# A change to a kernel

A Trainium2 kernel in raw Bass. Each change is traced through the code before it is run; then its result is given, and at the end why.

## The inputs

From the reference program:

~~~python
kernel_name = 'mk_decoder_postln_d2_seqx_r8_5334b3'
~~~

The reference program's inputs, by name, type and shape:

~~~text
x: float32 [16, 128, 256]
ctx_2048: float32 [16, 128, 256]
L0_attn_W: float32 [512, 256]
L0_attn_b: float32 [512]
L0_xattn_ssm_kernel: float32 [16, 256]
L0_xattn_D: float32 [16]
L0_ffn_select_weight: float32 [8, 256, 8]
L0_ffn_select_mean_diff: float32 [8, 256]
L0_ffn_imp_center: float32 [8]
L0_ffn_imp_slope: float32 [8]
L0_ffn_lora_update: float32 [8, 256, 8]
L0_ffn_lora_degen: float32 [8, 256, 8]
L0_ffn_bias_w: float32 [8, 256]
L0_ffn_debias_w: float32 [8, 256]
L1_attn_Wq: float32 [256, 256]
L1_attn_Wk: float32 [64, 256]
L1_attn_Wv: float32 [64, 256]
L1_attn_Wo: float32 [256, 256]
L1_xattn_ln_w: float32 [256]
L1_xattn_ln_b: float32 [256]
L1_xattn_wq: float32 [2048, 256]
L1_xattn_wq_scale: float32 []
L1_xattn_q_in_scale: float32 [256]
L1_xattn_wqx: float32 [2048, 256]
L1_xattn_wqx_scale: float32 []
L1_xattn_qx_in_scale: float32 [256]
L1_xattn_wk: float32 [1024, 256]
L1_xattn_wk_scale: float32 []
L1_xattn_k_in_scale: float32 [256]
L1_xattn_wv: float32 [1024, 256]
L1_xattn_wv_scale: float32 []
L1_xattn_v_in_scale: float32 [256]
L1_xattn_w_kv_x: float32 [2048, 256]
L1_xattn_qln_w: float32 [128]
L1_xattn_qln_b: float32 [128]
L1_xattn_kln_w: float32 [128]
L1_xattn_kln_b: float32 [128]
L1_xattn_qxln_w: float32 [128]
L1_xattn_qxln_b: float32 [128]
L1_xattn_kxln_w: float32 [128]
L1_xattn_kxln_b: float32 [128]
L1_xattn_wproj: float32 [256, 4096]
L1_xattn_proj_w_scale: float32 []
L1_xattn_proj_in_scale: float32 []
L1_xattn_proj_smooth: float32 [4096]
L1_ffn_w_gate: float32 [256, 8]
L1_ffn_w1: float32 [8, 256, 512]
L1_ffn_w3: float32 [8, 256, 512]
L1_ffn_w2: float32 [8, 512, 256]
~~~

## The kernel

This version passes the check below. Parts that the changes do not touch are left out, as marked.

~~~python
import numpy as np
import concourse.bass as bass
from concourse import mybir
from contextlib import ExitStack
F32, F32R, BF16 = mybir.dt.float32, mybir.dt.float32r, mybir.dt.bfloat16
I32, U16 = mybir.dt.int32, mybir.dt.uint16
ACT = mybir.ActivationFunctionType
ALU = mybir.AluOpType
AX = mybir.AxisListType
B, S, C = 16, 128, 256
P = 128
CB = C // P
TOK = B * S
# ... lines 14 to 17 left out
CH, CD = 16, 8
NE0, NS0 = 8, 8
SEL, UPD = NE0 * NS0, NE0 * NS0
FW = SEL + UPD + NE0
HQ, HKV, HD = 16, 4, 16
G, D = 8, 128
UW = 4 * D
# ... lines 25 to 29 left out
E, I = 8, 512
# ... lines 31 to 46 left out
        self.eng, self.sem, self.base, self.n, self.i, self.per = eng, sem, 0, 0, None, 0
# ... lines 48 to 85 left out
def build(nc, io, stop=99):
    ctx = ExitStack()
    with ctx:
        held = []
        def sem(name):
            held.append(nc.alloc_semaphore(name=name))
            return held[-1]
# ... lines 93 to 97 left out
        def sbuf(c, name, shape, dt):
            return c.enter_context(nc.sbuf_tensor(name, shape, dt))
        X = sbuf(ctx, "X", [P, B, C], F32)
        XT = sbuf(ctx, "XT", [P, CB, TOK], F32)
        small = sbuf(ctx, "small", [P, NSMALL], F32)
        ident = sbuf(ctx, "ident", [P, P], F32)
# ... lines 104 to 145 left out
def norm_layer(tag, nc, io, sem, sbuf, X, XT, small, ident, ps, col, cols, from_channels=False,
# ... lines 147 to 149 left out
    ctx = ExitStack()
    HB = B // 2
    with ctx:
        st = stats if stats is not None else sbuf(ctx, tag + "_st", [P, B, 6], F32)
        total, diff, var, rstd, shift, power = (sbuf(ctx, f"{tag}_m{k}", [P, B], F32) for k in range(6))
        s_tok = sem(tag + "_tok")
        s_var = sem(tag + "_var")
        s_rstd = sem(tag + "_rstd")
# ... lines 158 to 162 left out
        s_cst = sem(tag + "_cst")
# ... lines 164 to 172 left out
        with nc.Block() as block:
# ... lines 174 to 191 left out
            def _(pe):
# ... lines 193 to 211 left out
                if back:
                    for tg in range(NTG):
                        half, odd = tg // 2, tg % 2
# ... lines 215 to 229 left out
            def _(act):
                def evacuate(tg):
                    for k in range(CB):
                        act.wait_ge(s_back, tg * 2 + k + 1)
                        out, bank = XT[:, k, tg * W512:(tg + 1) * W512], ps[tg * 2 + k][:, :]
                        if affine:
                            ins = act.activation(out, bank, ACT.Identity, bias=col(affine[1], k), scale=col(affine[0], k))
                        else:
                            ins = act.activation(out, bank, ACT.Copy)
# ... lines 239 to 259 left out
            def _(dve):
                link = Links(dve, s_link)
                def statistics(half):
                    if through:
                        dve.wait_ge(d_in[half], 16)
                    if stats is None:
                        for b in range(half * HB, half * HB + HB):
                            if from_channels and b % 2 == 0:
                                dve.wait_ge(s_tok, b // 2 + 1)
                            ins = dve.bn_stats(st[:, b, :], tile(b))
# ... lines 270 to 293 left out
    ctx = ExitStack()
# ... lines 295 to 360 left out
def conv_layer(ct, d_c, nc, io, sem, sbuf, X, XT, small, ident, ps, col, cols):
    ctx = ExitStack()
    with ctx:
# ... lines 364 to 366 left out
        kv = sbuf(ctx, "kv", [P, 2, CB, W512], F32)
        prod = sbuf(ctx, "prod", [P, CB, W512], F32)
        d_t = [sem(f"b_dt{k}") for k in range(4)]
        s_rev, s_tz, s_kv, s_mm, s_prod, s_red, s_add = (sem("b_" + n) for n in
                                                        ("rev", "tz", "kv", "mm", "prod", "red", "add"))
        HB = B // 2
# ... lines 373 to 377 left out
        with nc.Block() as block:
# ... lines 379 to 388 left out
            def _(pool):
# ... lines 390 to 394 left out
                def products(u):
                    if u.before(2):
                        pool.wait_ge(s_mm, u.n - 1)
                    half = (u.g % 2) * HB
                    for k in range(CB):
                        c = ct_v[:, k, half:half + HB, bass.ds(head(u) * CD, CD)]
                        ins = pool.tensor_tensor(kv[:, u.g % 2, k, :].rearrange("p (b j i) -> p b j i", j=CD, i=CD),
# ... lines 402 to 419 left out
            def _(dve):
# ... lines 421 to 427 left out
                def queries(u):
                    dve.wait_ge(s_mm, u.n + 1)
                    half = (u.g % 2) * HB
# ... lines 431 to 446 left out
def routed_layer(nc, io, sem, sbuf, X, XT, small, ident, ps, col, cols):
    ctx = ExitStack()
    with ctx:
# ... lines 450 to 453 left out
        cst = sbuf(ctx, "cst", [P, FW], F32)
        ones = sbuf(ctx, "c_ones", [P, P], F32)
        prio = sbuf(ctx, "prio", [P, NE0], F32)
        u_ = sbuf(ctx, "u_", [P, B, SEL + UPD], F32)
# ... lines 458 to 460 left out
        sc = sbuf(ctx, "sc", [P, B, NE0], F32)
# ... lines 462 to 471 left out
        s_one, s_pr, s_cm, s_cst, s_mm, s_u, s_z, s_ex, s_mk, s_t, s_te, s_o, s_x, s_link = (
# ... lines 473 to 475 left out
        with nc.Block() as block:
# ... lines 477 to 488 left out
            def _(pool):
                pool.memset(ones[:, :], 1.0)
                for n in range(NE0):
                    ins = pool.memset(prio[:, n:n + 1], float(NE0 - n))
# ... lines 493 to 526 left out
            def _(act):
                for b in range(B):
                    ins = act.activation(sq[:, b, :], X[:, b, :], ACT.Square, accum_out=xx[:, b:b + 1])
# ... lines 530 to 537 left out
            def _(dve):
# ... lines 539 to 552 left out
                for q in range(B // 2):
# ... lines 554 to 557 left out
                    ins = dve.tensor_copy(xm[:, 2 * q:2 * q + 2, :], bank[:, :, SEL + UPD:FW])
# ... lines 559 to 584 left out
                for h in range(2):
                    bs = slice(h * 8, h * 8 + 8)
                    ins = dve.tensor_tensor(mk[:, bs, 0:UPD].rearrange("p b (n s) -> p b n s", s=NS0),
# ... lines 588 to 596 left out
def causal_layer(row_stats, quant, nc, io, sem, sbuf, X, XT, small, ident, ps, col, cols):
    ctx = ExitStack()
    with ctx:
        QB = HQ // HKV
# ... lines 601 to 608 left out
        qt = sbuf(ctx, "qt_", [P, 2, QB * P], F32)
        kd = sbuf(ctx, "kd", [P, 2, HKV, P], F32)
        v = sbuf(ctx, "d_v", [P, 2, HKV, HD + 1], F32)
        neg = sbuf(ctx, "neg", [P, 2, HKV], F32)
        sb_ = sbuf(ctx, "sb_", [P, 2, HKV, P], F32)
        pt = sbuf(ctx, "pt_", [P, 2, HKV, P], F32)
        rec = sbuf(ctx, "rec", [P, QB, HKV], F32)
# ... lines 616 to 620 left out
        (s_cst, s_xs, s_mm, s_q, s_k, s_s, s_mx, s_sub, s_ex, s_tp, s_cp, s_c, s_rc, s_cn, s_ct, s_cc, s_o, s_x) = (
            sem("d_" + n) for n in ("cst", "xs", "mm", "q", "k", "s", "mx", "sub", "ex", "tp", "cp", "c", "rc", "cn",
                                    "ct", "cc", "o", "x"))
        bQ, bK, bS, bT, bC, bF = ps[0], ps[1], ps[2:4], ps[4:6], ps[6], ps[7]
        PEEL = 2
        PER = 2 * QB
        def batch(u):
            return u.b * 2 + u.g // QB
        with nc.Block() as block:
# ... lines 630 to 653 left out
            def _(pe):
# ... lines 655 to 676 left out
                def scores(u):
# ... lines 678 to 722 left out
            def _(act):
# ... lines 724 to 730 left out
                def queries(u):
# ... lines 732 to 738 left out
                def exps(u):
# ... lines 740 to 748 left out
                def context(u):
# ... lines 750 to 752 left out
                    act.wait_ge(s_o, batch(u) + 1)
                    act.activation(cxt[:, :, :], bF[:, 0:C].rearrange("p (k s) -> p k s", k=CB),
                                   ACT.Copy).then_inc(s_cc, 1)
# ... lines 756 to 766 left out
            def _(dve):
                dve.sem_inc(s_x, 1)
                quant.constants(dve, col, cols).then_inc(s_const, 1)
                dve.wait_ge(s_const, 1)
                dve.wait_ge(s_cst, 4)
# ... lines 772 to 783 left out
                def maxima(u):
                    dve.wait_ge(s_s, u.n + 1)
                    bank = bS[u.g % 2][:, :].rearrange("p (h k) -> p h k", h=HKV)
                    dve.tensor_reduce(neg[:, u.g % 2, :], bank, AX.X, ALU.max).then_inc(s_mx, 1)
                    dve.wait_ge(s_mx, u.n + 1)
                    if u.before(2):
                        dve.wait_ge(s_tp, u.n - 1)
                    dve.tensor_tensor(sb_[:, u.g % 2, :, :], bank,
                                      neg[:, u.g % 2, :].unsqueeze(2).to_broadcast([P, HKV, P]),
                                      ALU.subtract).then_inc(s_sub, 1)
                def normal(u):
# ... lines 795 to 799 left out
                    dve.reciprocal(rec[:, :, :], c[:, :, :, HD]).then_inc(s_rc, 1)
# ... lines 801 to 806 left out
                def residual(u):
# ... lines 808 to 810 left out
                    dve.wait_ge(s_o, b + 2)
                    x = X[:, bass.ds(b, 1), :].rearrange("p a c -> p (a c)")
                    dve.tensor_tensor(x, x, bF[:, C:2 * C], ALU.add).then_inc(s_x, 1)
                def statistics(u):
                    if u.g % QB == QB - 1:
                        b = batch(u)
                        dve.wait_ge(s_x, b + 2)
# ... lines 818 to 825 left out
                dve.wait_ge(s_x, B + 1)
class Weights:
# ... lines 828 to 855 left out
    def scale(self, act, w, i):
# ... lines 857 to 862 left out
        for a, z, j in parts:
            ins = act.activation(raw[:, a:z], raw[:, a:z], ACT.Copy, scale=self.quant.fold[:, j, k:k + 1])
        if parts:
            ins.then_inc(self.s_scl, 1)
        else:
            act.sem_inc(self.s_scl, 1)
    def sums(self, dve, w, i):
# ... lines 870 to 874 left out
        dve.tensor_reduce(mean, self.raw(w, i)[:, 0:heads * D].rearrange("p (h d) -> p h d", d=D), AX.X, ALU.add
                          ).then_inc(self.s_sum, 1)
        dve.wait_ge(self.s_sum, self.count(w, i))
        dve.tensor_scalar(mean, mean, -1.0 / D, None, ALU.mult).then_inc(self.s_avg, 1)
    def centre(self, dve, w, i):
        heads = self.heads(w, i)
        dve.wait_ge(self.s_avg, self.count(w, i))
        hd = self.raw(w, i)[:, 0:heads * D].rearrange("p (h d) -> p h d", d=D)
        dve.tensor_tensor(hd, hd, self.mean[:, 0:heads].unsqueeze(2).to_broadcast([P, heads, D]), ALU.add
                          ).then_inc(self.s_ctr, 1)
    def high(self, act, w, i):
        act.wait_ge(self.s_ctr, self.count(w, i))
        act.activation(self.quant.whi[:, w % 2, i // CB, i % CB, :], self.raw(w, i), ACT.Copy).then_inc(self.s_hi, 1)
    def low(self, pool, w, i):
        pool.wait_ge(self.s_hi, self.count(w, i))
        pool.tensor_tensor(self.quant.wlo[:, w % 2, i // CB, i % CB, :], self.raw(w, i),
                           self.quant.whi[:, w % 2, i // CB, i % CB, :].bitcast(F32), ALU.subtract).then_inc(self.s_lo, 1)
    def rows_high(self, act, w, i):
        act.wait_ge(self.d_p, 16 * (w - self.first) + 16)
        act.activation(self.quant.phi[:, w % 2, i, :, :], self.raw_rows(w, i), ACT.Copy).then_inc(self.s_phi, 1)
    def rows_low(self, pool, w, i):
        pool.wait_ge(self.s_phi, self.count(w, i, 2))
        pool.tensor_tensor(self.quant.plo[:, w % 2, i, :, :], self.raw_rows(w, i),
                           self.quant.phi[:, w % 2, i, :, :].bitcast(F32), ALU.subtract).then_inc(self.s_plo, 1)
class Quant:
    def __init__(self, ctx, sbuf):
        self.whi = sbuf(ctx, "whi", [P, 2, 2, CB, UW], F32R)
        self.wlo = sbuf(ctx, "wlo", [P, 2, 2, CB, UW], F32R)
# ... lines 903 to 909 left out
    def constants(self, dve, col, cols):
# ... lines 911 to 915 left out
        for h, names in enumerate((("qw", "qb", "kw", "kb"), ("qxw", "qxb", "kxw", "kxb"))):
            for j, name in enumerate(names):
                k = (float(D) ** -0.5 if j < 2 else 1.0) * (1.0 if j % 2 else float(D) ** 0.5)
                ins = dve.tensor_scalar(self.aff[:, h, j:j + 1], col(name), k, None, ALU.mult)
        return ins
# ... lines 921 to 923 left out
    ctx = ExitStack()
# ... lines 925 to 932 left out
def round_codes(ctx, xq, quant, nc, io, sem, sbuf, X, XT, small, ident, ps, col, cols):
# ... lines 934 to 938 left out
    p2 = sbuf(ctx, "p20", [P, 2, TOK], BF16)
# ... lines 940 to 942 left out
    s_y, s_clamp, s_power, s_magic, s_signs, s_z, s_acted, s_copied = (
        sem("e_" + n) for n in ("y", "clamp", "power", "magic", "signs", "z", "acted", "copied"))
# ... lines 945 to 948 left out
    with nc.Block() as block:
# ... lines 950 to 958 left out
        def _(pe):
            pe.wait_ge(s_signs, 4)
            for n in range(N):
                for q in range(TILES):
# ... lines 963 to 970 left out
                    pe.matmul(bank(n, q), minus[:, :], m[:, n % 2, at], start=False, stop=True).then_inc(s_z, 1)
        @block.scalar
        def _(act):
            def scaled(n):
                if n >= 3:
                    act.wait_ge(s_z, (n - 2) * TILES)
                act.activation(y[:, n % 3, :], XT[:, n % CB, :], ACT.Copy,
                               scale=quant.inv[:, n // CB, n % CB:n % CB + 1]).then_inc(s_y, 1)
            scaled(0)
            scaled(1)
            for n in range(N):
                if n + 2 < N:
                    scaled(n + 2)
                for q in range(BY_ACT):
                    act.wait_ge(s_z, n * TILES + q + 1)
                    act.activation(code(n, q), bank(n, q), ACT.Copy).then_inc(s_acted, 1)
            act.wait_ge(s_acted, N * BY_ACT)
        @block.vector
        def _(dve):
            halves = [slice(h * HALF, (h + 1) * HALF) for h in range(2)]
            def round_up(n):
                dve.wait_ge(s_y, n + 1)
                for h in halves:
                    dve.tensor_scalar(y[:, n % 3, h], y[:, n % 3, h], FP8_MAX, -FP8_MAX, ALU.min, ALU.max).then_inc(s_clamp, 1)
                for i, h in enumerate(halves):
                    dve.wait_ge(s_clamp, 2 * n + i + 1)
                    dve.tensor_scalar(p2[:, n % 2, h].bitcast(U16), y[:, n % 3, h].bitcast(U16), 0x7F80, None,
                                      ALU.bitwise_and).then_inc(s_power, 1)
                if n >= 2:
                    dve.wait_ge(s_z, (n - 1) * TILES)
                for i, h in enumerate(halves):
                    dve.wait_ge(s_power, 2 * n + i + 1)
                    dve.tensor_scalar(m[:, n % 2, h], p2[:, n % 2, h], FP8_MIN_NORMAL, ROUND, ALU.max, ALU.mult
                                      ).then_inc(s_magic, 1)
            def copied(n):
                for q in range(BY_ACT, TILES):
                    dve.wait_ge(s_z, n * TILES + q + 1)
# ... lines 1008 to 1014 left out
class Pair:
    def __init__(self, n):
        self.n, self.w, self.b = n, n // B, n % B
        self.cross, self.p = divmod(self.w, PAIRS)
        self.slot, self.par, self.place = self.w % 2, n % 2, n % 4
def in_steps(stages):
    units = 2 * PAIRS * B
    for step in range(units + max(lag for _, lag in stages)):
        for stage, lag in stages:
            if 0 <= step - lag < units:
                stage(Pair(step - lag))
def attention(xq, row_stats, quant, nc, io, sem, sbuf, X, XT, small, ident, ps, col, cols):
    ctx = ExitStack()
    QW = 2 * D
    HEADS = 4
    UNITS = 2 * PAIRS * B
    SELF = PAIRS * B
    KEYS, VALUES, CROSS = 1, 2, 3
    CHI, CLO = 0, 1
    invsm, aff, pscale = quant.invsm, quant.aff, quant.pscale
    whi, wlo, phi, plo = quant.whi, quant.wlo, quant.phi, quant.plo
    with ctx:
        weights = Weights("aw_", quant, 1, io, sem, sbuf, ctx)
        raw = sbuf(ctx, "raw_context", [P, 2, CB, S], F32)
        stat = sbuf(ctx, "stat", [P, 2, 18], F32)
# ... lines 1040 to 1050 stand in the diff
        tot = sbuf(ctx, "tot", [P, 2, HEADS], F32)
        rec = sbuf(ctx, "rec_", [P, 2, HEADS], F32)
        y = sbuf(ctx, "y", [P, 2, HEADS * S], BF16)
        m = sbuf(ctx, "m", [P, 2, HEADS * S], BF16)
        t = sbuf(ctx, "t", [P, 2, HEADS * S], F32)
# ... lines 1056 to 1064 stand in the diff
        def context(u, after):
            b = u.n - (SELF - B) - after
            return b if 0 <= b < B else None
        def piece(u, first, every, count):
            i, off = divmod(u.b - first, every)
            return i if u.w + 1 < 2 * PAIRS and off == 0 and 0 <= i < count else None
        with nc.Block() as block:
            @block.sync
            def _(sp):
                def load_weights(u):
                    if piece(u, 1, 1, 1) is not None:
                        weights.load(sp, u.w + 1)
                        weights.load_rows(sp, u.w + 1)
                def load_context(u):
                    b = context(u, 1)
                    if b is None:
                        return
                    if b >= 2:
                        sp.wait_ge(s_clo, b - 1)
                    sp.dma_start(raw[:, b % 2, :, :], io["ctxT"].rearrange("(k p) n -> p k n", p=P)[
                        :, :, b * S:(b + 1) * S]).then_inc(d_c[b % 2], 16)
# ... lines 1086 to 1092 stand in the diff
                    if u.w and u.b == 0:
                        pe.wait_ge(weights.s_lo, weights.count(u.w, CB - 1))
                    x = columns(CROSS if u.cross else 0, u.b)
                    for k in range(CB):
                        pe.matmul(bQ[:, :], x[:, k, :], whi[:, u.slot, 0, k, :], start=(k == 0), stop=False)
                        mm = pe.matmul(bQ[:, :], x[:, k, :], wlo[:, u.slot, 0, k, :], start=False, stop=(k == CB - 1))
                    mm.then_inc(s_q, 1)
# ... lines 1100 to 1105 stand in the diff
                        if u.p == 0:
                            pe.wait_ge(s_clo, u.b + 1)
                        hi, lo = columns(CHI, u.b), columns(CLO, u.b)
                        for k in range(CB):
                            pe.matmul(bKV[:, :], hi[:, k, :], whi[:, u.slot, 1, k, :], start=(k == 0), stop=False)
                            pe.matmul(bKV[:, :], hi[:, k, :], wlo[:, u.slot, 1, k, :], start=False, stop=False)
                            mm = pe.matmul(bKV[:, :], lo[:, k, :], whi[:, u.slot, 1, k, :], start=False, stop=(k == CB - 1))
                    else:
                        for a, e, j in ((0, QW, KEYS), (QW, UW, VALUES)):
                            x = columns(j, u.b)
                            for k in range(CB):
                                pe.matmul(bKV[:, a:e], x[:, k, :], whi[:, u.slot, 1, k, a:e], start=(k == 0), stop=False)
                                mm = pe.matmul(bKV[:, a:e], x[:, k, :], wlo[:, u.slot, 1, k, a:e], start=False,
                                               stop=(k == CB - 1))
                    mm.then_inc(s_kv, 1)
                def turn_q(u):
                    pe.wait_ge(s_qn, u.n + 1)
                    if u.n >= 1:
                        pe.wait_ge(s_qt, u.n)
                    for h in range(HEADS):
                        mm = pe.transpose(bTQ[:, h * S:(h + 1) * S], qn[:, u.par, h, :], ident[:, :])
                    mm.then_inc(s_tq, 1)
                def turn_k(u):
                    pe.wait_ge(s_kvn, u.n + 1)
# ... lines 1130 to 1136 stand in the diff
                    pe.wait_ge(s_kt, u.n + 1)
                    if u.n >= 1:
                        pe.wait_ge(s_ex, u.n)
                    for h in range(HEADS):
                        mm = pe.matmul(bS[:, h * S:(h + 1) * S], qkt[:, u.par, h, :], qkt[:, u.par, HEADS + h // 2, :],
                                       start=True, stop=True)
                    mm.then_inc(s_sc, 1)
# ... lines 1144 to 1160 stand in the diff
                    if u.n >= 1:
                        pe.wait_ge(s_x, u.n)
                    if u.w and u.b == 0:
                        pe.wait_ge(weights.s_plo, weights.count(u.w, 1, 2))
                    for h in range(HEADS):
                        for part in (phi, plo):
# ... lines 1167 to 1173 stand in the diff
                def context_high(u):
                    b = context(u, 3)
                    if b is None:
                        return
                    act.wait_ge(d_c[b % 2], 16 * (b // 2) + 16)
                    act.wait_ge(s_kv, SELF - B + b + 1)
                    act.activation(columns(CHI, b), raw[:, b % 2, :, :], ACT.Copy).then_inc(s_chi, 1)
                def prepare(u):
                    i = piece(u, 3, 1, PIECES)
                    if i is not None:
                        weights.scale(act, u.w + 1, i)
                    i = piece(u, 7, 2, PIECES)
                    if i is not None:
                        if u.w:
                            act.wait_ge(s_kv, u.w * B)
                        weights.high(act, u.w + 1, i)
                    i = piece(u, 10, 2, 2)
                    if i is not None:
                        if u.w:
                            act.wait_ge(s_w, u.w * B)
                        weights.rows_high(act, u.w + 1, i)
                def turned_q(u):
                    act.wait_ge(s_tq, u.n + 1)
                    if u.n >= 2:
                        act.wait_ge(s_sc, u.n - 1)
                    a = aff[:, u.cross, :]
                    act.activation(qkt[:, u.par, 0:HEADS, :], bTQ[:, :].rearrange("p (h s) -> p h s", h=HEADS),
                                   ACT.Identity, bias=a[:, 1:2], scale=a[:, 0:1]).then_inc(s_qt, 1)
                def turned_k(u):
                    act.wait_ge(s_tk, u.n + 1)
                    if u.n >= 2:
                        act.wait_ge(s_sc, u.n - 1)
# ... lines 1206 to 1211 stand in the diff
                        act.wait_ge(s_tp, u.n - 1)
                    for h in range(HEADS):
                        ins = act.activation(pr[:, u.par, h, :], bS[:, h * S:(h + 1) * S], ACT.Exp,
                                             bias=neg[:, u.par, h:h + 1], accum_out=tot[:, u.par, h:h + 1])
                    ins.then_inc(s_ex, 1)
                def turned_p(u):
# ... lines 1218 to 1224 stand in the diff
                        act.wait_ge(s_t, u.n - 1)
                    for h in range(HEADS):
                        head = HEADS * u.w + h
# ... lines 1228 to 1240 stand in the diff
                        return
                    pool.wait_ge(s_chi, b + 1)
                    pool.tensor_tensor(columns(CLO, b), raw[:, b % 2, :, :], columns(CHI, b).bitcast(F32),
                                       ALU.subtract).then_inc(s_clo, 1)
                def prepare(u):
                    i = piece(u, 7, 2, PIECES)
                    if i is not None:
                        if u.w:
                            pool.wait_ge(s_kv, u.w * B)
                        weights.low(pool, u.w + 1, i)
                    i = piece(u, 10, 2, 2)
                    if i is not None:
                        if u.w:
                            pool.wait_ge(s_w, u.w * B)
                        weights.rows_low(pool, u.w + 1, i)
                def deviation(u):
                    pool.wait_ge(s_stat, u.n + 1)
                    v = var[:, u.par, :]
                    pool.tensor_tensor(v, stat[:, u.par, 2:18:3], deps[:, :], ALU.add).then_inc(s_var, 1)
                    pool.wait_ge(s_var, u.n + 1)
# ... lines 1261 to 1267 stand in the diff
                                       rec[:, u.par, :].unsqueeze(2).to_broadcast([P, HEADS, S]), ALU.mult).then_inc(s_pn, 1)
                def rounded(u):
                    pool.wait_ge(s_t, u.n + 1)
# ... lines 1271 to 1280 stand in the diff
                        dve.wait_ge(s_var, u.n - 1)
                    for h in range(2):
                        two = bQ[:, h * QW:(h + 1) * QW].rearrange("p (h d) -> p d h", h=2)
                        dve.bn_stats(stat[:, u.par, 6 * h:6 * h + 6], two)
                def key_statistics(u):
                    dve.wait_ge(s_kv, u.n + 1)
                    two = bKV[:, 0:QW].rearrange("p (h d) -> p d h", h=2)
                    dve.bn_stats(stat[:, u.par, 12:18], two).then_inc(s_stat, 1)
                def apply_q(u):
                    dve.wait_ge(s_rstd, u.n + 1)
                    if u.n >= 2:
# ... lines 1292 to 1303 stand in the diff
                        dve.wait_ge(s_ex, u.n - 1)
                    dve.tensor_reduce(neg[:, u.par, :], bS[:, :].rearrange("p (h s) -> p h s", h=HEADS),
                                      AX.X, ALU.max, negate=True).then_inc(s_neg, 1)
                def reciprocals(u):
                    dve.wait_ge(s_ex, u.n + 1)
                    if u.n >= 2:
                        dve.wait_ge(s_pn, u.n - 1)
                    dve.reciprocal(rec[:, u.par, :], tot[:, u.par, :]).then_inc(s_rec, 1)
                def clamp(u):
                    dve.wait_ge(s_y, u.n + 1)
                    dve.tensor_scalar(y[:, u.par, :], y[:, u.par, :], FP8_MAX, -FP8_MAX, ALU.min, ALU.max).then_inc(s_yc, 1)
                def power(u):
                    dve.wait_ge(s_yc, u.n + 1)
                    if u.n >= 2:
                        dve.wait_ge(s_z, u.n - 1)
                    dve.tensor_scalar(m[:, u.par, :].bitcast(U16), y[:, u.par, :].bitcast(U16), 0x7F80, None,
                                      ALU.bitwise_and).then_inc(s_p2, 1)
                def magic(u):
                    dve.wait_ge(s_p2, u.n + 1)
                    dve.tensor_scalar(m[:, u.par, :], m[:, u.par, :], FP8_MIN_NORMAL, ROUND, ALU.max, ALU.mult).then_inc(s_m, 1)
                def rounding(u):
                    dve.wait_ge(s_m, u.n + 1)
                    dve.tensor_tensor(t[:, u.par, :], y[:, u.par, :], m[:, u.par, :], ALU.add).then_inc(s_t, 1)
                def residual(u):
                    dve.wait_ge(s_w, u.n + 1)
                    dve.scalar_tensor_tensor(X[:, u.b, :], bW[:, 0:C], pscale[:, 0:1], X[:, u.b, :], ALU.mult, ALU.add
                                             ).then_inc(s_x, 1)
                    if u.w == 2 * PAIRS - 1:
                        dve.wait_ge(s_x, u.n + 1)
                        dve.bn_stats(row_stats[:, u.b, :], X[:, u.b, :])
                def prepare(u):
                    i = piece(u, 5, 2, PIECES)
                    if i is not None:
                        weights.sums(dve, u.w + 1, i)
# ... lines 1338 to 1345 stand in the diff
        self.gate = sbuf(ctx, "moe_gate", [P, CB, E], F32)
        self.low = sbuf(ctx, "w_low", [P, 2, E, 2 * I], F32R)
        self.high = sbuf(ctx, "w_high", [P, 2, E, 2 * I], F32R)
        self.w2 = sbuf(ctx, "w2", [P, E, 2 * I], F32)
        self.up_loaded = nc.alloc_semaphore(name="experts_up_loaded")
        self.w2_loaded = nc.alloc_semaphore(name="experts_w2_loaded")
    def load_up(self, sp, io, experts):
        for e in experts:
            for i, name in enumerate(("w1", "w3")):
# ... lines 1355 to 1362 left out
def moe_layer(experts, nc, io, sem, sbuf, X, XT, small, ident, ps, col, cols):
    ctx = ExitStack()
# ... lines 1365 to 1369 left out
    with ctx:
        spare = XT[:, :, :].rearrange("p k n -> p (k n)")
        HB = B // 2
        taken = HB * ROW
        xrow = [spare[:, 0:taken].rearrange("p (b c) -> p b c", b=HB),
                sbuf(ctx, "f_xrow", [P, HB, ROW], F32)[:, :, :]]
        buf = []
        for n, inner in ((B, E),) * 7 + ((E, B), (1, E * B), (1, P), (1, P), (NT + 1, E)):
            buf.append(spare[:, taken:taken + n * inner].rearrange("p (b e) -> p b e", e=inner))
            taken += n * inner
        lg, ex, p_, one, two, mask, pos, count, all_ones, tri, ones, past = buf
        all_ones, tri, ones = all_ones[:, 0, :], tri[:, 0, :], ones[:, 0, :]
        h, ht = (spare[:, i * 2 * I:(i + 1) * 2 * I].rearrange("p (b c) -> p b c", b=2) for i in range(2))
# ... lines 1383 to 1404 left out
        (s_hi, s_lo, s_xh, s_cst, s_row, s_xrow, s_th, s_d, s_ex, s_mask, s_cnt, s_rows, s_own, s_xt, s_xe, s_up, s_si, s_mu, s_ht,
         s_he, s_y, s_wr, s_wt, s_ye, s_go, s_link) = (sem("f_" + n) for n in (
             "hi", "lo", "xh", "cst", "row", "xrow", "th", "d", "ex", "mask", "cnt", "rows", "own", "xt", "xe", "up", "si", "mu",
             "ht", "he", "y", "wr", "wt", "ye", "go", "link"))
        bX, bU, bH, bY = ps[0], (ps[1:3], ps[3:5]), ps[5], ps[6:8]
        PER, PEEL = 3, 2
        TURN_X, UP, DOWN, ADD = 2, 3, 4, 5
        def slot(u):
            return u.b_par * PER + u.g
        with nc.Block() as block:
# ... lines 1415 to 1428 left out
            def _(pe):
                pe.wait_ge(s_cst, 4)
# ... lines 1431 to 1444 left out
                def turn_x(u):
# ... lines 1446 to 1448 left out
                    for k in range(CB):
                        mm = pe.transpose(bX[:, k * P:(k + 1) * P], xin[:, slot(u), k * P:(k + 1) * P], ident[:, :])
# ... lines 1451 to 1465 left out
                def turn_h(u):
# ... lines 1467 to 1469 left out
                    for j in range(IB):
                        mm = pe.transpose(bH[:, j * P:(j + 1) * P], h[:, slot(u) % 2, j * P:(j + 1) * P], ident[:, :])
                    mm.then_inc(s_ht, 1)
                def down(u):
                    place = (u.g + DOWN) % PER
                    if u.peeled and u.n == NT - 1 and place == 0:
                        place = PER
# ... lines 1477 to 1479 left out
                    for j in range(IB):
                        mm = pe.matmul(bY[slot(u) % 2][:, 0:C], ht[:, slot(u) % 2, j * P:(j + 1) * P],
                                       w2[:, bass.ds(expert[place], 1), j * C:(j + 1) * C], start=(j == 0), stop=(j == IB - 1))
                    mm.then_inc(s_y, 1)
                skewed(pe, NT // PER, PER, [(load_experts, UP), (turn_h, DOWN), (turn_x, TURN_X), (up, UP), (down, DOWN)], PEEL)
            @block.scalar
            def _(act):
# ... lines 1487 to 1489 left out
                act.activation(ex[:, :, :], p_[:, :, :], ACT.Exp, scale=SOFTCAP).then_inc(s_ex, 1)
                for b in range(B):
                    act.activation(xrow[b // HB][:, b % HB, 0:C], X[:, b, :], ACT.Copy).then_inc(s_xrow, 1)
                act.wait_ge(d_init, 16)
                act.wait_ge(experts.up_loaded, 16 * 2 * E)
                for e in range(0, E, PIECE):
                    for i in range(2):
                        act.activation(high[:, i, e:e + PIECE, :], low[:, i, e:e + PIECE, :].bitcast(F32), ACT.Copy
                                       ).then_inc(s_hi, 1)
                def turned_x(u):
# ... lines 1500 to 1502 left out
                    act.activation(xhi[:, slot(u) % 2, :], bX[:, 0:C], ACT.Copy).then_inc(s_xh, 1)
# ... lines 1504 to 1508 left out
                def turned_h(u):
                    act.wait_ge(s_ht, u.n + 1)
                    if u.before(2):
                        act.wait_ge(s_y, u.n - 1)
                    act.activation(ht[:, slot(u) % 2, :], bH[:, :], ACT.Copy).then_inc(s_he, 1)
                skewed(act, NT // PER, PER, [(turned_h, DOWN), (turned_x, TURN_X), (silu, UP)], PEEL)
            @block.gpsimd
            def _(pool):
# ... lines 1517 to 1522 left out
                for n in range(E):
                    ins = pool.memset(prio[:, n:n + 1], float(E - n))
                ins.then_inc(s_cst, 1)
                pool.memset(ones[:, :], 1.0).then_inc(s_cst, 1)
                pool.memset(tri[:, :], 1.0).then_inc(s_cst, 1)
                pool.wait_ge(s_cst, 3)
                pool.affine_select(out=tri[:, :], in_=tri[:, :], compare_op=ALU.is_ge, fill=0.0,
                                   base=-1, pattern=[[1, P]], channel_multiplier=-1).then_inc(s_cst, 1)
# ... lines 1531 to 1551 left out
            def _(dve):
# ... lines 1553 to 1558 left out
                dve.wait_ge(s_cst, 1)
                dve.wait_ge(s_row, 2)
                link(dve.tensor_reduce(mx[:, :], lg[:, :, :], AX.X, ALU.max))
                dve.tensor_tensor(p_[:, :, :], lg[:, :, :], over(mx[:, :]), ALU.subtract).then_inc(s_d, 1)
                dve.wait_ge(s_ex, 1)
# ... lines 1564 to 1575 left out
                dve.tensor_tensor(mask[:, :, :], one[:, :, :], two[:, :, :], ALU.add).then_inc(s_mask, 1)
# ... lines 1577 to 1607 left out
                for e in range(0, E, PIECE):
                    for i in range(2):
                        dve.wait_ge(s_hi, e // PIECE * 2 + i + 1)
                        dve.tensor_tensor(low[:, i, e:e + PIECE, :], low[:, i, e:e + PIECE, :].bitcast(F32),
                                          high[:, i, e:e + PIECE, :].bitcast(F32), ALU.subtract).then_inc(s_lo, 1)
# ... lines 1613 to 1631 left out
                def result(u):
                    dve.wait_ge(s_wt, u.n + 1)
                    dve.wait_ge(s_y, u.n + 1)
# ... lines 1635 to 1639 left out
def _launch_arrays(i):
# ... lines 1641 to 1654 left out
    ctx = a["ctx_2048"].reshape(TOK, C)
# ... lines 1656 to 1664 left out
    QB, PAD = HQ // HKV, P // HKV
# ... lines 1666 to 1674 left out
    kv = a[n + "w_kv_x"].reshape(2, G * D, C)
# ... lines 1676 to 1695 left out
~~~

## The check

Each version is built for the chip and then run in the instruction-level simulator with its race detector on. The run must end, and the outputs must be finite and agree with the reference within bounds. A version can fail by a data race, a semaphore race, a deadlock, NaN or inf, wrong values, a read of memory that it has not written, or a refusal by the build. The simulator fills memory that was never written with NaN and refuses most reads of bytes that still belong to an earlier tile.

## Change 1, to the kernel above

~~~diff
--- before.py
+++ after.py
@@ -1040,11 +1040,14 @@
         var = sbuf(ctx, "var", [P, 2, 6], F32)
         half = sbuf(ctx, "half", [P, 6], F32)
         deps = sbuf(ctx, "deps", [P, 6], F32)
-        rstd = sbuf(ctx, "rstd", [P, 2, 8], F32)
+        rstd = sbuf(ctx, "rstd", [P, 2, 6], F32)
         spare = XT[:, :, :].rearrange("p k n -> p (k n)")
         qn = spare[:, 0:2 * UW].rearrange("p (i h d) -> p i h d", i=2, h=HEADS)
-        kvn = spare[:, 2 * UW:6 * UW].rearrange("p (i h d) -> p i h d", i=4, h=HEADS)
-        pt = spare[:, 6 * UW:8 * UW].rearrange("p (i n) -> p i n", i=2)
+        kn = spare[:, 2 * UW:3 * UW].rearrange("p (i h d) -> p i h d", i=2, h=2)
+        vhi = sbuf(ctx, "vhi", [P, 4, 2, D], F32R)
+        vlo = sbuf(ctx, "vlo", [P, 4, 2, D], F32R)
+        pthi = sbuf(ctx, "pthi", [P, 2, HEADS * S], F32R)
+        ptlo = sbuf(ctx, "ptlo", [P, 2, HEADS * S], F32R)
         qkt = sbuf(ctx, "qkt", [P, 2, HEADS + 2, S], F32)
         neg = sbuf(ctx, "neg_", [P, 2, HEADS], F32)
         pr = sbuf(ctx, "pr_", [P, 2, HEADS, S], F32)
@@ -1056,9 +1059,9 @@
         z = sbuf(ctx, "z", [P, 2, HEADS * S], F32R)
         d_c = [sem(f"u_dc{k}") for k in range(2)]
         names = ("cst", "chi", "clo", "q", "kv", "stat", "var", "rstd", "qn", "kvn", "tq", "tk", "qt", "kt", "sc", "neg",
-                 "ex", "rec", "pn", "tp", "pt", "o", "y", "yc", "p2", "m", "t", "z", "w", "x")
+                 "ex", "rec", "pn", "tp", "pt", "ptl", "vh", "vl", "o", "y", "yc", "p2", "m", "t", "z", "w", "x")
         (s_cst, s_chi, s_clo, s_q, s_kv, s_stat, s_var, s_rstd, s_qn, s_kvn, s_tq, s_tk, s_qt, s_kt, s_sc, s_neg,
-         s_ex, s_rec, s_pn, s_tp, s_pt, s_o, s_y, s_yc, s_p2, s_m, s_t, s_z, s_w, s_x) = (sem(f"u_{n}") for n in names)
+         s_ex, s_rec, s_pn, s_tp, s_pt, s_ptl, s_vh, s_vl, s_o, s_y, s_yc, s_p2, s_m, s_t, s_z, s_w, s_x) = (sem(f"u_{n}") for n in names)
         bQ, bKV, bTQ, bTK, bS, bR, bO, bW = ps
         def columns(j, b):
             return xq[:, j, :, b * S:(b + 1) * S]
@@ -1086,7 +1089,7 @@
                 in_steps([(load_weights, 0), (load_context, 0)])
             @block.tensor
             def _(pe):
-                pe.wait_ge(s_cst, 3)
+                pe.wait_ge(s_cst, 2)
                 def queries(u):
                     if u.n >= 1:
                         pe.wait_ge(s_qn, u.n)
@@ -1100,6 +1103,7 @@
                 def keys_values(u):
                     if u.n >= 1:
                         pe.wait_ge(s_kvn, u.n)
+                        pe.wait_ge(s_vl, u.n)
                     if u.w and u.b == 0:
                         pe.wait_ge(weights.s_lo, weights.count(u.w, PIECES - 1))
                     if u.cross:
@@ -1130,7 +1134,7 @@
                     if u.n >= 1:
                         pe.wait_ge(s_kt, u.n)
                     for h in range(2):
-                        mm = pe.transpose(bTK[:, h * S:(h + 1) * S], kvn[:, u.place, h, :], ident[:, :])
+                        mm = pe.transpose(bTK[:, h * S:(h + 1) * S], kn[:, u.par, h, :], ident[:, :])
                     mm.then_inc(s_tk, 1)
                 def scores(u):
                     pe.wait_ge(s_qt, u.n + 1)
@@ -1144,17 +1148,20 @@
                 def turn_p(u):
                     pe.wait_ge(s_pn, u.n + 1)
                     if u.n >= 1:
-                        pe.wait_ge(s_pt, u.n)
+                        pe.wait_ge(s_ptl, u.n)
                     for h in range(HEADS):
                         mm = pe.transpose(bR[:, h * S:(h + 1) * S], pr[:, u.par, h, :], ident[:, :])
                     mm.then_inc(s_tp, 1)
                 def values(u):
-                    pe.wait_ge(s_pt, u.n + 1)
+                    pe.wait_ge(s_ptl, u.n + 1)
+                    pe.wait_ge(s_vl, u.n + 1)
                     if u.n >= 1:
                         pe.wait_ge(s_y, u.n)
                     for w in range(2):
                         two = slice(w * 2 * S, (w + 1) * 2 * S)
-                        mm = pe.matmul(bO[:, two], kvn[:, u.place, 2 + w, :], pt[:, u.par, two], start=True, stop=True)
+                        pe.matmul(bO[:, two], vhi[:, u.place, w, :], pthi[:, u.par, two], start=True, stop=False)
+                        pe.matmul(bO[:, two], vhi[:, u.place, w, :], ptlo[:, u.par, two], start=False, stop=False)
+                        mm = pe.matmul(bO[:, two], vlo[:, u.place, w, :], pthi[:, u.par, two], start=False, stop=True)
                     mm.then_inc(s_o, 1)
                 def output(u):
                     pe.wait_ge(s_z, u.n + 1)
@@ -1167,7 +1174,7 @@
                             mm = pe.matmul(bW[:, 0:C], z[:, u.par, h * S:(h + 1) * S], part[:, u.slot, h // 2, h % 2, :],
                                            start=(h == 0 and part is phi), stop=(h == HEADS - 1 and part is plo))
                     mm.then_inc(s_w, 1)
-                in_steps([(queries, 0), (keys_values, 0), (turn_p, 3), (turn_q, 1), (output, 5), (turn_k, 1), (values, 3),
+                in_steps([(turn_p, 3), (keys_values, 0), (queries, 0), (turn_k, 1), (turn_q, 1), (values, 3), (output, 5),
                           (scores, 1)])
             @block.scalar
             def _(act):
@@ -1206,6 +1213,12 @@
                     a = aff[:, u.cross, :]
                     act.activation(qkt[:, u.par, HEADS:HEADS + 2, :], bTK[:, 0:2 * S].rearrange("p (h s) -> p h s", h=2),
                                    ACT.Identity, bias=a[:, 3:4], scale=a[:, 2:3]).then_inc(s_kt, 1)
+                def values_high(u):
+                    act.wait_ge(s_kv, u.n + 1)
+                    if u.n >= 4:
+                        act.wait_ge(s_o, u.n - 3)
+                    act.activation(vhi[:, u.place, :, :], bKV[:, QW:UW].rearrange("p (h d) -> p h d", h=2), ACT.Copy
+                                   ).then_inc(s_vh, 1)
                 def exps(u):
                     act.wait_ge(s_neg, u.n + 1)
                     if u.n >= 2:
@@ -1218,7 +1231,7 @@
                     act.wait_ge(s_tp, u.n + 1)
                     if u.n >= 2:
                         act.wait_ge(s_o, u.n - 1)
-                    act.activation(pt[:, u.par, :], bR[:, :], ACT.Copy).then_inc(s_pt, 1)
+                    act.activation(pthi[:, u.par, :], bR[:, :], ACT.Copy).then_inc(s_pt, 1)
                 def scaled(u):
                     act.wait_ge(s_o, u.n + 1)
                     if u.n >= 2:
@@ -1228,13 +1241,13 @@
                         ins = act.activation(y[:, u.par, h * S:(h + 1) * S], bO[:, h * S:(h + 1) * S], ACT.Copy,
                                              scale=invsm[:, head:head + 1])
                     ins.then_inc(s_y, 1)
-                in_steps([(turned_q, 2), (turned_k, 2), (prepare, 0), (context_high, 0), (scaled, 4), (exps, 2), (turned_p, 3)])
+                in_steps([(prepare, 0), (context_high, 0), (turned_p, 4), (exps, 3), (values_high, 1), (turned_q, 2),
+                          (turned_k, 2), (scaled, 4)])
             @block.gpsimd
             def _(pool):
                 pool.memset(half[:, :], -0.5).then_inc(s_cst, 1)
-                pool.memset(rstd[:, :, :], 1.0).then_inc(s_cst, 1)
                 pool.memset(deps[:, :], D * LN_EPS).then_inc(s_cst, 1)
-                pool.wait_ge(s_cst, 3)
+                pool.wait_ge(s_cst, 2)
                 def context_low(u):
                     b = context(u, 4)
                     if b is None:
@@ -1261,7 +1274,7 @@
                     if u.n >= 2:
                         pool.wait_ge(s_qn, u.n - 1)
                         pool.wait_ge(s_kvn, u.n - 1)
-                    pool.tensor_tensor(rstd[:, u.par, 0:6], v, half[:, :], ALU.pow).then_inc(s_rstd, 1)
+                    pool.tensor_tensor(rstd[:, u.par, :], v, half[:, :], ALU.pow).then_inc(s_rstd, 1)
                 def normalise(u):
                     pool.wait_ge(s_rec, u.n + 1)
                     pool.tensor_tensor(pr[:, u.par, :, :], pr[:, u.par, :, :],
@@ -1271,10 +1284,10 @@
                     if u.n >= 2:
                         pool.wait_ge(s_w, u.n - 1)
                     pool.tensor_tensor(z[:, u.par, :], t[:, u.par, :], m[:, u.par, :], ALU.subtract).then_inc(s_z, 1)
-                in_steps([(rounded, 5), (deviation, 0), (prepare, 0), (context_low, 0), (normalise, 2)])
+                in_steps([(prepare, 0), (context_low, 0), (normalise, 2), (deviation, 0), (rounded, 4)])
             @block.vector
             def _(dve):
-                dve.wait_ge(s_cst, 3)
+                dve.wait_ge(s_cst, 2)
                 def query_statistics(u):
                     dve.wait_ge(s_q, u.n + 1)
                     if u.n >= 2:
@@ -1292,12 +1305,21 @@
                         dve.wait_ge(s_tq, u.n - 1)
                     dve.tensor_tensor(qn[:, u.par, :, :], bQ[:, :].rearrange("p (h d) -> p h d", h=HEADS),
                                       rstd[:, u.par, 0:4].unsqueeze(2).to_broadcast([P, HEADS, D]), ALU.mult).then_inc(s_qn, 1)
-                def apply_kv(u):
+                def apply_k(u):
                     dve.wait_ge(s_rstd, u.n + 1)
-                    if u.n >= 4:
-                        dve.wait_ge(s_o, u.n - 3)
-                    dve.tensor_tensor(kvn[:, u.place, :, :], bKV[:, :].rearrange("p (h d) -> p h d", h=HEADS),
-                                      rstd[:, u.par, 4:8].unsqueeze(2).to_broadcast([P, HEADS, D]), ALU.mult).then_inc(s_kvn, 1)
+                    if u.n >= 2:
+                        dve.wait_ge(s_tk, u.n - 1)
+                    dve.tensor_tensor(kn[:, u.par, :, :], bKV[:, 0:QW].rearrange("p (h d) -> p h d", h=2),
+                                      rstd[:, u.par, 4:6].unsqueeze(2).to_broadcast([P, 2, D]), ALU.mult).then_inc(s_kvn, 1)
+                def values_low(u):
+                    dve.wait_ge(s_vh, u.n + 1)
+                    dve.tensor_tensor(vlo[:, u.place, :, :], bKV[:, QW:UW].rearrange("p (h d) -> p h d", h=2),
+                                      vhi[:, u.place, :, :].bitcast(F32), ALU.subtract).then_inc(s_vl, 1)
+                def turned_p_low(u):
+                    dve.wait_ge(s_pt, u.n + 1)
+                    if u.n >= 2:
+                        dve.wait_ge(s_o, u.n - 1)
+                    dve.tensor_tensor(ptlo[:, u.par, :], bR[:, :], pthi[:, u.par, :].bitcast(F32), ALU.subtract).then_inc(s_ptl, 1)
                 def maxima(u):
                     dve.wait_ge(s_sc, u.n + 1)
                     if u.n >= 2:
@@ -1338,8 +1360,9 @@
                     i = piece(u, 6, 2, PIECES)
                     if i is not None:
                         weights.centre(dve, u.w + 1, i)
-                in_steps([(apply_kv, 1), (maxima, 2), (query_statistics, 0), (clamp, 4), (key_statistics, 0), (power, 4),
-                          (magic, 4), (reciprocals, 2), (rounding, 4), (residual, 5), (prepare, 0), (apply_q, 0)])
+                in_steps([(clamp, 4), (turned_p_low, 3), (power, 4), (reciprocals, 2), (magic, 4), (key_statistics, 0),
+                          (query_statistics, 0), (prepare, 0), (rounding, 4), (values_low, 0), (residual, 5),
+                          (apply_k, 0), (maxima, 1), (apply_q, 0)])
                 dve.wait_ge(s_x, UNITS)
 class Experts:
     def __init__(self, ctx, sbuf, nc):
~~~

### Trace

1. Hunks in order.
- `rstd` shrinks from 8 to 6 columns. `kvn` and `pt` leave `spare`, `kn` takes its place, and `vhi`, `vlo`, `pthi`, `ptlo` are new F32R buffers.
- Semaphores `ptl`, `vh`, `vl` are added to both lists.
- The `s_cst` waits go from 3 to 2 and the `rstd` memset is dropped.
- PE: `keys_values` also waits `s_vl`. `turn_k` reads `kn`. `turn_p` and `values` wait `s_ptl`. `values` issues three products per half of `bO`. The stages are reordered.
- ACT: `values_high` reads `bKV` and writes `vhi`; `turned_p` writes `pthi`; stages reordered, with new lags.
- Pool: `rstd` is written whole; stages reordered, with `rounded` at lag 4.
- DVE: `apply_kv` becomes `apply_k`, `values_low`, `turned_p_low`; stages reordered.

2. Shapes. `kn` spans 3*512-2*512 = 512 columns = 2*2*128, which fits. `vhi` and `vlo` take 4*2*128*4 = 4096 bytes each, `pthi` and `ptlo` 2*512*4 = 4096 each, 16 KiB more per partition. Other sizes are left out, so no total can be formed. In `values`, stationary [128,128] and moving [128,256] are both F32R, and the output is 256 fp32 in one bank. The half for w=0 stops before w=1 starts, so the second `start=True` clears no sum still open. The product hi*hi + hi*lo + lo*hi is the scheme already used for the cross keys. Legal.

3. Constants. `half` and `deps` each increment `s_cst`, giving 2, and all three waits ask for 2. Columns 6 and 7 of `rstd` held 1.0 for the values. `apply_k` reads only `4:6` and `apply_q` only `0:4`. All six are written by `deviation`, so the missing memset leaves no reader behind.

4. Do the stage orders deadlock? At step 0 PE runs `keys_values(0)` then `queries(0)`. DVE runs `key_statistics(0)`, `query_statistics(0)`, then `values_low(0)`, which needs `s_vh` >= 1. ACT gives that at its step 1, needing only `s_kv` >= 1. `apply_k(0)` needs `s_rstd` 1 from Pool `deviation(0)`, which needs `s_stat` 1. At step 1 PE needs `s_kvn` 1, `s_vl` 1, `s_qn` 1, all from DVE step 0. PE `scores(0)` needs `s_qt` and `s_kt` from ACT step 2, which comes after `values_high(1)` and `s_kv` 2, already issued. DVE `maxima(0)` then passes.

5. A fuller step, 5: DVE `clamp(1)` needs `s_y` 2 from ACT step 5. `turned_p_low(2)` needs ACT `turned_p(2)` at step 6, which needs PE `turn_p(2)` at the head of step 5, which needs `s_pn` 3 from Pool step 4 and `s_ptl` 2 from DVE step 4. `residual(0)` needs `s_w` 1. PE `output(0)` stands behind `values(2)`, which needs `s_ptl` 3, given earlier in the same DVE step, and `s_z` 1 comes from Pool step 4. No cycle among the printed waits. At the tail each stage still runs all units, so no consumer lacks its producer.

6. The PE swap puts `queries(n)` behind `keys_values(n)`, while `context_high` waits, of PE's work, only `s_kv` before overwriting `columns(CHI, b)`, the same index 0 that self queries read. Can it overwrite too early? ACT reaches `context_high` for unit n at step n+3. At step n+2 it ran `turned_q(n)`, waiting `s_tq` >= n+1, and PE issues `turn_q(n)` after `queries(n)`. The skill's TensorE page says matmuls complete in program order, so the read is over. The weight-slot waits, 7 or more units into the next weight, have the same cover.

7. The DVE swap. `stat[:, par, :]` is filled by two stages. `query_statistics` writes `0:6` and `6:12` through `dve.bn_stats(stat[:, u.par, 6 * h:6 * h + 6], two)` with no increment. `key_statistics` writes `12:18` with `.then_inc(s_stat, 1)`. Which one comes last now? The new list reads `(key_statistics, 0), (query_statistics, 0)`, where the old one had the query stage first. So `s_stat` reaches 1 when only `12:18` is written.

8. Pool side for u=0: `pool.wait_ge(s_stat, u.n + 1)` passes at 1, then `pool.tensor_tensor(v, stat[:, u.par, 2:18:3], deps[:, :], ALU.add)` reads columns 2, 5, 8, 11, 14, 17. The first four belong to `query_statistics(0)`. Does another wait order them? Before `deviation(0)` Pool waits `s_cst` 2 only; `prepare(0)`, `context_low(0)` and `normalise` do nothing at step 0. DVE meanwhile waits `s_q` >= 1 for `queries(0)`, which PE issues after the matmuls that raised `s_kv`. Nothing orders write and read. It recurs for every unit: at n=2 DVE `query_statistics(2)` waits `s_var` >= 1, which covers unit 0's read, not unit 2's. At u=0 the bytes read may also be not yet written, so a failure by a read of memory not yet written could follow from the same fault.

9. `bKV` readers. `values_high(n)` waits `s_kv` >= n+1 and reads `bKV[:, QW:UW]` on ACT. `key_statistics(n)` waits the same value and reads `bKV[:, 0:QW]` on DVE. Different columns, but one bank and all four quadrants. The skill's PSUM page counts ScalarE read against VectorE read in one bank and quadrant as a collision, disjoint columns included. For u=0 no wait joins them; `apply_k(0)` follows `values_low(0)`, which waits `s_vh`, but the statistics come earlier. A second unordered pair, in the same early window.

10. Remaining reuse. `vhi` slot n%4 waits `s_o` >= n-3. `vlo` follows through `s_vh`. `pthi` and `ptlo` wait `s_o` >= n-1. `kn` waits `s_tk` >= n-1. `bR` is refilled only after `s_ptl` >= n, which follows `s_pt`. `bKV` is refilled after `s_kvn` and `s_vl`, the latter covering ACT's read. `key_statistics(n)` writes `stat` without its own `s_var` wait, but DVE's `apply_k(n-2)` already waited `s_rstd`, which follows that read. These close.

11. Weighing. The `stat` fault holds on every schedule, since the increment precedes the query writes in program order and Pool waits on nothing later. The ACT/DVE overlap on `bKV` is of the same class and as early. A read of `stat` bytes not yet written is the rival symptom, but it is a consequence of the missing order. The forecast is a data race reported in the first unit of attention.

Verdict before the run: it fails with a data race (chance of passing: 4 in 100).

### Result

The version failed with a data race.

~~~text
PsumBankConflict: PSUM bank conflict (core 0): Activation READ(ps1) and the earlier DVE READ(ps1) both use PSUM bank 1, partitions 0-31, and nothing orders them: the earlier instruction is DVE instruction #770 and engine Activation is only synchronized with DVE instructions through #769.
Prior Instruction I-16300 : DVE BNStats wait:S[u_kv]>=1 out=[dt.float32@stat_set+12:[[36, 128], [1, 6]]] in=[dt.float32@ps1_set:[[512, 128], [1, 128], [128, 2]]]  update:S[u_stat]++1
Current Instruction I-11450 : ACT Activation wait:S[u_kv]>=1 out=[dt.float32r@vhi_set:[[1024, 128], [1, 256]]] in=[dt.float32@ps1_set+256:[[512, 128], [1, 256]], 0, 1, 0] func=ActivationFunctionType.Copy  update:S[u_vh]++1
~~~

## Trying a fix

Step 9 found it: ACT's `s_vh` read of `ps1`, `bKV`, is ordered by `s_kv` only, against DVE #770, `key_statistics`. ACT must wait `s_stat`. Step 7's early `s_stat` needs the query statistics first. Likewise ACT `prepare(7)` stands before `turned_p(3)`, closing a deadlock through DVE step 6.

~~~diff
--- before.py
+++ after.py
@@ -1215,5 +1215,5 @@
                                    ACT.Identity, bias=a[:, 3:4], scale=a[:, 2:3]).then_inc(s_kt, 1)
                 def values_high(u):
-                    act.wait_ge(s_kv, u.n + 1)
+                    act.wait_ge(s_stat, u.n + 1)
                     if u.n >= 4:
                         act.wait_ge(s_o, u.n - 3)
@@ -1242,5 +1242,5 @@
                                              scale=invsm[:, head:head + 1])
                     ins.then_inc(s_y, 1)
-                in_steps([(prepare, 0), (context_high, 0), (turned_p, 4), (exps, 3), (values_high, 1), (turned_q, 2),
+                in_steps([(context_high, 0), (turned_p, 4), (exps, 3), (prepare, 0), (values_high, 1), (turned_q, 2),
                           (turned_k, 2), (scaled, 4)])
             @block.gpsimd
@@ -1361,6 +1361,6 @@
                     if i is not None:
                         weights.centre(dve, u.w + 1, i)
-                in_steps([(clamp, 4), (turned_p_low, 3), (power, 4), (reciprocals, 2), (magic, 4), (key_statistics, 0),
-                          (query_statistics, 0), (prepare, 0), (rounding, 4), (values_low, 0), (residual, 5),
+                in_steps([(clamp, 4), (turned_p_low, 3), (power, 4), (reciprocals, 2), (magic, 4), (query_statistics, 0),
+                          (key_statistics, 0), (prepare, 0), (rounding, 4), (values_low, 0), (residual, 5),
                           (apply_k, 0), (maxima, 1), (apply_q, 0)])
                 dve.wait_ge(s_x, UNITS)
~~~

`s_stat` now follows all statistics, and ACT reads `bKV` after them. At step 7 ACT `high` waits `s_ctr` from DVE step 6, which stands behind `turned_p_low(3)` and `reciprocals(4)`; with `prepare` after `turned_p` and `exps` both are served. `key_statistics` needs no `values_high`, so the new wait closes no cycle. The risk left is a left-out wait in `Weights`, or another reuse pair that the first fault hid; the printed waits show none. Chance of passing: 84 in 100.

The patched version passed the check.

The run confirms the three hunks together (not run on a chip): both reads of `bKV` and all `stat` writes are now ordered, a cure. The `prepare` hunk was not tested alone, and its deadlock likely holds, resting on the left-out `count`. The sentence that `key_statistics` needs no `values_high` is true only of the same unit: for n >= 1 `key_statistics(n)` waits `s_kv` for `keys_values(n)`, which waits `s_vl` >= n and so needs `values_high(n-1)`. That one stands ahead of `values_high(n)` in ACT's queue, as do `turned_p` and `exps`, for which DVE's stages ahead of `key_statistics(n)` wait, so the new wait still closes no cycle. Given up are the overlap of the two reads and the change's swap of the statistics; an increment after `query_statistics` too, with Pool waiting for both, could have kept the swap.

## Why change 1 failed

The deciding rule, in the message and on the skill's PSUM page, goes by bank and 32-partition quadrant, reads against reads included. The first kernel had no ACT reader of `bKV`; DVE made both the statistics and `kvn`, and `query_statistics` came before the stage that raised `s_stat`.

A chip would be harmed when the reads overlap in time: the skill's PSUM page measured `PSUM_COLLISION` and wrong data for ScalarE read with VectorE read (this kernel not run on a chip).

The trace in hindsight. Step 9 decided it: it named this bank, both reads, unit 0 and the rule. Step 11 ranked the `stat` fault of steps 7 and 8 above it, so the reported pair stood second.

The `stat` fault is real in the printed code, but the message does not show it, and the read of unwritten `stat` raised as a rival was not seen in a run. The patched version lacks it, as `key_statistics` is again the last to write `stat`.

Step 5's "No cycle among the printed waits" is likely false for the change's own ACT order, given the left-out `count`. At step 7 ACT `prepare` waits `s_ctr` from DVE step 6, where `turned_p_low(3)` stands before DVE's `prepare` and waits for ACT `turned_p(3)`, which stands behind ACT's `prepare`. The walk did not go that far, and the run that passed had `prepare` moved. Step 2 formed no space total, as sizes are left out; the build accepted them.

To carry over. When a change gives a second engine a read of a PSUM bank, look for an order, by one wait or a chain of waits, between it and every access of the first engine to that bank and quadrant, even where both only read and the columns differ. When stages that share one completion semaphore swap places, check that the increment still follows the last write.
